# A change to a kernel

A Trainium2 kernel in Tile for eight cores. Each change is traced through the code before it is run; then its result is given, and at the end why.

## The inputs

From the reference program:

~~~python
kernel_name = 'mk_rec_standalone_d1_rec_9885f0'
~~~

The reference program's inputs, by name, type and shape, before any split over the cores:

~~~text
r_inputs: bfloat16 [4096, 201, 64]
L0_rec_att_bn_gamma: bfloat16 [192]
L0_rec_att_bn_beta: bfloat16 [192]
L0_rec_att_bn_mean: bfloat16 [192]
L0_rec_att_bn_var: bfloat16 [192]
L0_rec_att_W1: bfloat16 [192, 128]
L0_rec_att_b1: bfloat16 [128]
L0_rec_att_W2: bfloat16 [128, 64]
L0_rec_att_b2: bfloat16 [64]
L0_rec_att_W3: bfloat16 [64, 1]
L0_rec_att_b3: bfloat16 [1]
L0_rec_din_bn_gamma: bfloat16 [128]
L0_rec_din_bn_beta: bfloat16 [128]
L0_rec_din_bn_mean: bfloat16 [128]
L0_rec_din_bn_var: bfloat16 [128]
L0_rec_din_W1: bfloat16 [128, 200]
L0_rec_din_b1: bfloat16 [200]
L0_rec_din_W2: bfloat16 [200, 80]
L0_rec_din_b2: bfloat16 [80]
L0_rec_f_W: bfloat16 [80, 1]
L0_rec_f_b: bfloat16 [1]
~~~

## The kernel

This version passes the check below.

~~~python
from contextlib import ExitStack
import concourse.tile as tile
from concourse import bass, mybir
from concourse import dve_ops
BF = mybir.dt.bfloat16
F32 = mybir.dt.float32
ALU = mybir.AluOpType
ACTF = mybir.ActivationFunctionType
ENG = mybir.EngineType
NB = 512
BLK = 32
NBLK = NB // BLK
SL = 50
IB = 25
NI = NBLK * IB
CH = 4
NCH = NI // CH
G = 2
EPS = 0.001
SLOPE = 0.0003
XTB = 7
BIG = 3.4028234663852886e38
def input_shard_spec():
    return {"r_inputs": (("core_a", "core_b", "hbm"), None, None)}
def col(v):
    return v.rearrange("(p o) -> p o", o=1)
def kernel(tc, ins, outs):
    nc = tc.nc
    x = ins["r_inputs"]
    P = {k[len("L0_rec_"):]: v for k, v in ins.items() if k != "r_inputs"}
    out = outs[0]
    with ExitStack() as es:
        es.enter_context(nc.allow_non_contiguous_dma(reason="small parameter vectors"))
        es.enter_context(nc.allow_low_precision(reason="bf16 activations"))
        cst = es.enter_context(tc.sbuf_pool(name="cst", bufs=1))
        xnp = es.enter_context(tc.sbuf_pool(name="xn", bufs=10))
        xtp = es.enter_context(tc.sbuf_pool(name="xt", bufs=XTB))
        h1p = es.enter_context(tc.sbuf_pool(name="h1", bufs=3))
        h2p = es.enter_context(tc.sbuf_pool(name="h2", bufs=9))
        aip = es.enter_context(tc.sbuf_pool(name="ai", bufs=2))
        map_ = es.enter_context(tc.sbuf_pool(name="ma", bufs=3))
        psp = es.enter_context(tc.psum_pool(name="psp", bufs=1))
        pa = [psp.tile([128, 512], F32, name=f"pa{r}") for r in range(2)]
        pb = psp.tile([128, 2, 512], F32, name="pb")
        p2 = [psp.tile([128, 512], F32, name=f"p2{q}") for q in range(2)]
        zw = psp.tile([128, 512], F32, name="zw")
        px = psp.tile([128, 512], F32, name="px")
        es.enter_context(tc.manual_schedule(engines={ENG.PE, ENG.Activation, ENG.DVE, ENG.Pool}))
        xn, xt = [None] * NBLK, [None] * NBLK
        def xsrc(k):
            return x[k * BLK:(k + 1) * BLK, 0:200, :].rearrange("b (j s) d -> b j (s d)", j=4)
        def load(k):
            xn[k] = xnp.tile([128, SL * 64], BF, name="xn")
            nc.sync.dma_start(out=xn[k][:], in_=xsrc(k))
        def flip(k):
            xt[k] = xtp.tile([128, IB, 128], BF, name="xt")
            nc.sync.dma_start_transpose(out=xt[k][:], in_=xn[k][:])
        def row(v):
            return v.rearrange("(o p) -> o p", o=1)
        def twice(v):
            return v.unsqueeze(0).to_broadcast([2] + list(v.shape))
        cuts = [0, 8, 16, IB]
        pieces = list(zip(cuts, cuts[1:]))
        xn0 = [cst.tile([128, b - a, 128], BF, name=f"xn0{a}") for a, b in pieces]
        xt0 = [cst.tile([128, b - a, 128], BF, name=f"xt0{a}") for a, b in pieces]
        def load0(q):
            a, b = pieces[q]
            nc.sync.dma_start(out=xn0[q][:].rearrange("p i q -> p (i q)"), in_=xsrc(0)[:, :, a * 128:b * 128])
        vgv = cst.tile([2, 192], BF, name="vgv")
        vbm = cst.tile([2, 192], BF, name="vbm")
        w1 = cst.tile([128, 3, 128], BF, name="w1")
        news = cst.tile([128, 4, 64], BF, name="news")
        b1 = cst.tile([65, 128], BF, name="b1")
        nc.scalar.dma_start(out=vgv[1:2, :], in_=row(P["att_bn_var"]))
        nc.gpsimd.dma_start(out=vgv[0:1, :], in_=row(P["att_bn_gamma"]))
        load0(0)
        for r in range(2):
            (nc.scalar if r else nc.sync).dma_start(out=w1[r * 64:(r + 1) * 64],
                                                    in_=P["att_W1"].rearrange("(c p) h -> p c h", p=64))
        nc.gpsimd.dma_start(out=vbm[0:1, :], in_=row(P["att_bn_beta"]))
        nc.gpsimd.dma_start(out=vbm[1:2, :], in_=row(P["att_bn_mean"]))
        load0(1)
        nc.sync.dma_start(out=news[:], in_=x[:, 200, :].rearrange("(n p) d -> p n d", p=128))
        load0(2)
        nc.scalar.preload_act_table_set("sigmoid_and_others")
        for k in range(1, XTB):
            load(k)
            if k > 1:
                flip(k - 1)
        ident = cst.tile([128, 128], BF, name="ident")
        nc.vector.memset(ident[:], 1.0)
        nc.gpsimd.affine_select(out=ident[:], in_=ident[:], compare_op=ALU.is_equal, fill=0.0, base=0,
                                pattern=[[-1, 128]], channel_multiplier=1)
        nc.gpsimd.dma_start(out=b1[64:65, :], in_=row(P["att_b1"]))
        half = cst.tile([128, 3], F32, name="half")
        nc.vector.memset(half[:], -0.5)
        mask = cst.tile([128, BLK], BF, name="mask")
        nc.vector.memset(mask[:], 1.0)
        newst = cst.tile([65, NB + BLK], BF, name="newst")
        nc.vector.memset(newst[0:64, NB:NB + BLK], 0.0)
        nc.vector.memset(newst[64:65, :], 1.0)
        def flip0(q, parts):
            o = 0
            for bank, n, copy in parts:
                pt = bank[:].bitcast(BF).rearrange("p (i q) -> p i q", q=128)
                for i in range(n):
                    nc.tensor.transpose(pt[:, i, :], xn0[q][:, o + i, :], ident[:])
                copy(out=xt0[q][:, o:o + n, :], in_=pt[:, 0:n, :])
                o += n
        pv = zw[:, 0:64].bitcast(BF)
        av = [cst.tile([128, 3, 2], F32, name=f"av{q}") for q in range(2)]
        def columns(v, q):
            for c in range(3):
                for r in range(2):
                    nc.tensor.transpose(pv[r * 64:(r + 1) * 64, 6 * q + 2 * c:6 * q + 2 * c + 2],
                                        v[:, c * 64:(c + 1) * 64], ident[0:2, 0:2])
            nc.vector.tensor_copy(out=av[q][:], in_=pv[:, 6 * q:6 * q + 6].rearrange("p (c q) -> p c q", q=2))
        columns(vgv, 0)
        ve = cst.tile([128, 3], F32, name="ve")
        nc.vector.tensor_scalar(out=ve[:], in0=av[0][:, :, 1], scalar1=EPS, scalar2=None, op0=ALU.add)
        rs_ = [cst.tile([128, 2], F32, name="rs0"), cst.tile([128, 1], F32, name="rs1")]
        nc.gpsimd.tensor_tensor(out=rs_[0][:], in0=ve[:, 0:2], in1=half[:, 0:2], op=ALU.pow)
        nc.gpsimd.tensor_tensor(out=rs_[1][:], in0=ve[:, 2:3], in1=half[:, 2:3], op=ALU.pow)
        flip0(0, [(px, 8, nc.scalar.copy)])
        wg = cst.tile([128, 2, 128], F32, name="wg")
        for c in (1, 0):
            nc.vector.tensor_scalar(out=wg[:, c, :], in0=w1[:, c, :], scalar1=av[0][:, c, 0:1], scalar2=None,
                                    op0=ALU.mult)
        columns(vbm, 1)
        tb = cst.tile([128, 128], F32, name="tb")
        nc.vector.tensor_scalar(out=tb[:], in0=wg[:, 1, :], scalar1=rs_[0][:, 1:2], scalar2=None, op0=ALU.mult)
        aw = cst.tile([128, 128], BF, name="aw")
        nc.vector.scalar_tensor_tensor(out=aw[:], in0=wg[:, 0, :], scalar=rs_[0][:, 0:1], in1=tb[:],
                                       op0=ALU.mult, op1=ALU.subtract)
        sc = cst.tile([64, 3], F32, name="sc")
        nc.vector.tensor_mul(out=sc[:, 0:2], in0=rs_[0][0:64, :], in1=av[0][0:64, 0:2, 0])
        nc.vector.tensor_mul(out=sc[:, 2:3], in0=rs_[1][0:64, :], in1=av[0][0:64, 2:3, 0])
        bw = cst.tile([65, 128], BF, name="bw")
        sh = cst.tile([64, 3], F32, name="sh")
        shb = cst.tile([64, 3], BF, name="shb")
        nc.vector.tensor_mul(out=sh[:], in0=sc[:], in1=av[1][0:64, :, 1])
        nc.vector.tensor_sub(out=shb[:], in0=av[1][0:64, :, 0], in1=sh[:])
        nc.vector.scalar_tensor_tensor(out=bw[0:64, :], in0=w1[0:64, 2, :], scalar=sc[:, 2:3], in1=tb[0:64, :],
                                       op0=ALU.mult, op1=ALU.add)
        i32 = cst.tile([128, 32], BF, name="i32")
        nc.gpsimd.tensor_add(out=i32[:], in0=ident[:, 0:32], in1=ident[:, 64:96])
        ind = cst.tile([128, CH, 32, 4], BF, name="ind")
        for i in range(CH):
            nc.gpsimd.tensor_copy(out=ind[:, i, :, :], in_=i32[:].unsqueeze(2).to_broadcast([128, 32, 4]))
        flip0(1, [(p2[1], 8, nc.vector.tensor_copy)])
        pn = p2[0][0:64, 0:256].bitcast(BF)
        for n in range(4):
            nc.tensor.transpose(pn[:, n * 128:(n + 1) * 128], news[:, n, :], ident[:])
        nc.scalar.copy(out=newst[0:64, 0:NB], in_=pn)
        w2 = cst.tile([128, 64], BF, name="w2")
        b2 = cst.tile([128, 1], BF, name="b2")
        w3 = cst.tile([128, 2], BF, name="w3")
        b3 = cst.tile([128, 1], BF, name="b3")
        nc.gpsimd.dma_start(out=w2[:], in_=P["att_W2"][:, :])
        for r in range(2):
            nc.gpsimd.dma_start(out=b2[r * 64:(r + 1) * 64, :], in_=col(P["att_b2"]))
        nc.gpsimd.memset(w3[:], 0.0)
        for r in range(2):
            nc.gpsimd.dma_start(out=w3[r * 64:(r + 1) * 64, r:r + 1], in_=P["att_W3"][:, :])
        nc.gpsimd.dma_start(out=b3[:], in_=P["att_b3"].rearrange("(o q) -> o q", o=1).to_broadcast([128, 1]))
        nc.gpsimd.affine_select(out=mask[:], in_=mask[:], compare_op=ALU.is_ge, fill=0.0, base=0,
                                pattern=[[-4, BLK]], channel_multiplier=1)
        nc.gpsimd.affine_select(out=mask[:], in_=mask[:], compare_op=ALU.is_ge, fill=0.0, base=3,
                                pattern=[[4, BLK]], channel_multiplier=-1)
        b2f = cst.tile([128, 1], F32, name="b2f")
        nc.gpsimd.tensor_copy(out=b2f[:], in_=b2[:])
        b3f = cst.tile([128, 1], F32, name="b3f")
        nc.gpsimd.tensor_copy(out=b3f[:], in_=b3[:])
        CCG = ((0, 1), (1, 4), (4, 10), (10, 16))
        ccx = [cst.tile([128, b - a, BLK * 4], F32, name=f"ccx{a}") for a, b in CCG]
        ce = [cst.tile([128, 4, 128], BF, name=f"ce{q}") for q in range(4)]
        pc = zw
        def cc_of(k):
            q = [q for q, (a, b) in enumerate(CCG) if a <= k < b][0]
            return ccx[q][:, k - CCG[q][0], :]
        def batch_part():
            for c in range(3):
                nc.tensor.matmul(p2[0][64:65, 256:384], shb[:, c:c + 1], w1[0:64, c, :], start=c == 0, stop=c == 2)
            nc.vector.tensor_add(out=bw[64:65, :], in0=p2[0][64:65, 256:384], in1=b1[64:65, :])
            nc.tensor.matmul(pc[:], bw[:], newst[:, 0:NB], start=True, stop=True)
            spread(0, nc.vector.tensor_copy)
        def spread(q, copy):
            a, b = CCG[q]
            copy(out=ccx[q][:].rearrange("h k (b j) -> h (k b) j", j=4),
                 in_=pc[:, a * BLK:b * BLK].unsqueeze(2).to_broadcast([128, (b - a) * BLK, 4]))
        def by_rows(q, copy):
            for k in range(4 * q, 4 * q + 4):
                for r in range(2):
                    nc.tensor.matmul(px[r * 64:(r + 1) * 64, (k - 4 * q) * 128:(k - 4 * q + 1) * 128],
                                     newst[:, k * BLK:k * BLK + 64], bw[:], start=True, stop=True)
            copy(out=ce[q][:].rearrange("p k h -> p (k h)"), in_=px[:])
        dv = cst.tile([64, 4, 2], BF, name="dv")
        d1 = cst.tile([64, 2, 200], BF, name="d1")
        db1 = cst.tile([65, 200], BF, name="db1")
        d2 = [cst.tile([101, 2, 80], BF, name=f"d2{q}") for q in range(2)]
        fw = [cst.tile([80, 1], BF, name=f"fw{q}") for q in range(2)]
        fb = cst.tile([1, 1], BF, name="fb")
        dvv = cst.tile([64, 2], F32, name="dvv")
        dsc = cst.tile([64, 2], F32, name="dsc")
        dsh = cst.tile([64, 2], F32, name="dsh")
        dshb = cst.tile([64, 2], BF, name="dshb")
        du = cst.tile([128, 200], BF, name="du")
        dn = cst.tile([65, 200], BF, name="dn")
        fbf = cst.tile([1, 1], F32, name="fbf")
        a1 = [cst.tile([101, 2, NB], BF, name=f"a1{q}") for q in range(2)]
        a2 = [cst.tile([80, NB], BF, name=f"a2{q}") for q in range(2)]
        y = cst.tile([1, NB], BF, name="y")
        def head_load():
            for q, n in enumerate(("gamma", "beta", "mean", "var")):
                nc.gpsimd.dma_start(out=dv[:, q, :], in_=P["din_bn_" + n].rearrange("(c p) -> p c", p=64))
            nc.gpsimd.dma_start(out=d1[:], in_=P["din_W1"].rearrange("(c p) h -> p c h", p=64))
            nc.gpsimd.dma_start(out=db1[64:65, :], in_=row(P["din_b1"]))
            nc.gpsimd.dma_start(out=d2[0][0:100], in_=P["din_W2"].rearrange("(c p) h -> p c h", p=100))
            nc.gpsimd.dma_start(out=d2[0][100:101, 0, :], in_=row(P["din_b2"]))
            nc.gpsimd.dma_start(out=fw[0][:], in_=P["f_W"][:, :])
            nc.gpsimd.dma_start(out=fb[:], in_=col(P["f_b"]))
        def head_fold():
            g = nc.gpsimd
            g.tensor_scalar(out=dvv[:], in0=dv[:, 3, :], scalar1=EPS, scalar2=1.0, op0=ALU.add, op1=ALU.mult)
            g.tensor_tensor(out=dsc[:], in0=dvv[:], in1=half[0:64, 0:2], op=ALU.pow)
            g.tensor_mul(out=dsc[:], in0=dsc[:], in1=dv[:, 0, :])
            g.tensor_mul(out=dsh[:], in0=dsc[:], in1=dv[:, 2, :])
            g.tensor_sub(out=dshb[:], in0=dv[:, 1, :], in1=dsh[:])
            g.tensor_scalar(out=du[0:64, :], in0=d1[:, 0, :], scalar1=dsc[:, 0:1], scalar2=1.0,
                            op0=ALU.mult, op1=ALU.mult)
            g.tensor_scalar(out=dn[0:64, :], in0=d1[:, 1, :], scalar1=dsc[:, 1:2], scalar2=1.0,
                            op0=ALU.mult, op1=ALU.mult)
            g.dma_start(out=du[64:128, :], in_=du[0:64, :])
            g.tensor_scalar(out=d2[1][0:100], in0=d2[0][0:100], scalar1=-1.0, scalar2=1.0, op0=ALU.mult, op1=ALU.mult)
            g.tensor_scalar(out=fw[1][:], in0=fw[0][:], scalar1=-1.0, scalar2=1.0, op0=ALU.mult, op1=ALU.mult)
            g.memset(a1[0][:, 0, :], 1.0)
            g.tensor_copy(out=fbf[:], in_=fb[:])
        def head_bias():
            for c in range(2):
                nc.tensor.matmul(px[64:65, 0:200], dshb[:, c:c + 1], d1[:, c, :], start=c == 0, stop=c == 1)
            nc.vector.tensor_add(out=dn[64:65, :], in0=px[64:65, 0:200], in1=db1[64:65, :])
        def leaky(o0, o1, z, dve):
            if dve:
                nc.vector.tensor_scalar(out=o0, in0=z, scalar1=0.0, scalar2=None, op0=ALU.max)
                nc.vector.tensor_scalar(out=o1, in0=z, scalar1=-SLOPE, scalar2=0.0, op0=ALU.mult, op1=ALU.max)
            else:
                nc.scalar.activation(out=o0, in_=z, func=ACTF.Relu)
                nc.scalar.activation(out=o1, in_=z, func=ACTF.Relu, scale=-SLOPE)
        def head(lo, hi, banks, dve=(False, False, False)):
            s, n = slice(lo, hi), hi - lo
            for m in range(2):
                ms = slice(m * 100, (m + 1) * 100)
                pd = banks[m][0:100, 0:n]
                nc.tensor.matmul(pd, dn[:, ms], newst[:, s], start=True, stop=False)
                nc.tensor.matmul(pd, du[:, ms], ust[:, s], start=False, stop=True)
                leaky(a1[0][0:100, m, s], a1[1][0:100, m, s], pd, dve[m])
                yield
            pd = banks[2][0:80, 0:n]
            nc.tensor.matmul(pd, d2[0][0:101, 0, :], a1[0][0:101, 0, s], start=True, stop=False)
            nc.tensor.matmul(pd, d2[1][0:100, 0, :], a1[1][0:100, 0, s], start=False, stop=False)
            nc.tensor.matmul(pd, d2[0][0:100, 1, :], a1[0][0:100, 1, s], start=False, stop=False)
            nc.tensor.matmul(pd, d2[1][0:100, 1, :], a1[1][0:100, 1, s], start=False, stop=True)
            leaky(a2[0][:, s], a2[1][:, s], pd, dve[2])
            yield
            pd = banks[3][0:1, 0:n]
            for q in range(2):
                nc.tensor.matmul(pd, fw[q][:], a2[q][:, s], start=q == 0, stop=q == 1)
            nc.scalar.activation(out=y[:, s], in_=pd, func=ACTF.Sigmoid, bias=fbf[:, 0:1])
        ust = cst.tile([128, NB], BF, name="ust")
        h1s, h2s, mas, ais = {}, {}, {}, {}
        def xt_ap(k, rs, i, n):
            if k:
                return xt[k][rs, i:i + n, :]
            q = [q for q, (a, b) in enumerate(pieces) if a <= i < b][0]
            return xt0[q][rs, i - cuts[q]:i - cuts[q] + n, :]
        def xn_ap(k, i, r):
            o = i * 128 + r * 64
            if k:
                return xn[k][:, o:o + 64]
            q = [q for q, (a, b) in enumerate(pieces) if a <= i < b][0]
            return xn0[q][:, i - cuts[q], r * 64:(r + 1) * 64]
        def segs(c):
            i = c * CH
            while i < (c + 1) * CH:
                k = i // IB
                e = min((c + 1) * CH, (k + 1) * IB)
                yield k, i - k * IB, e - i, i - c * CH
                i = e
        def row_tile(bank, c, r, open_=False):
            rs = slice(r * 64, (r + 1) * 64)
            for k, i0, n, o in segs(c):
                nc.tensor.matmul(bank[:, o * 128:(o + n) * 128], aw[rs, :], xt_ap(k, rs, i0, n),
                                 start=o == 0, stop=not open_, skip_group_check=True)
        def batch_tile(c):
            for k, i0, n, o in segs(c):
                nc.tensor.matmul(pa[1][:, o * 128:(o + n) * 128], ce[k // 4][64:128, k % 4, :], ind[64:128, 0:n, :, :],
                                 start=False, stop=True, skip_group_check=True)
        def addrelu(o_ap, i_ap, c):
            for k, i0, n, o in segs(c):
                sl = slice(o * 128, (o + n) * 128)
                nc.vector.custom_op(
                    dve_ops.TENSOR_ADD_SAT,
                    out=o_ap[:, sl].rearrange("p (i q) -> p i q", q=128),
                    in0=i_ap[:, sl].rearrange("p (i q) -> p i q", q=128),
                    in1=cc_of(k).unsqueeze(1).to_broadcast([128, n, 128]), s0=BIG, s1=0.0)
        def l1(n, between=None):
            a, b = n * G, n * G + 1
            row_tile(pa[1], a, 1, True)
            row_tile(pa[0], a, 0)
            if between is None:
                batch_tile(a)
            row_tile(pb[:, 0, :], b, 0)
            row_tile(pb[:, 1, :], b, 1)
            if between is not None:
                between()
                batch_tile(a)
            ha = [h1p.tile([128, 512], BF, name=f"ha{r}") for r in range(2)]
            hb = h1p.tile([128, 2, 512], BF, name="hb")
            h1s[a] = [h[:] for h in ha]
            h1s[b] = [hb[:, r, :] for r in range(2)]
            nc.scalar.activation(out=ha[1][:], in_=pa[1][:], func=ACTF.Relu)
            addrelu(ha[0][:], pa[0][:], a)
            ss = list(segs(b))
            if len(ss) == 1:
                nc.vector.custom_op(
                    dve_ops.TENSOR_ADD_SAT,
                    out=hb[:].rearrange("p r (i q) -> p (r i) q", q=128),
                    in0=pb[:].rearrange("p r (i q) -> p (r i) q", q=128),
                    in1=cc_of(ss[0][0]).unsqueeze(1).to_broadcast([128, 2 * CH, 128]), s0=BIG, s1=0.0)
            else:
                for r in range(2):
                    addrelu(hb[:, r, :], pb[:, r, :], b)
        def l2(c):
            for r in range(2):
                nc.tensor.matmul(p2[c % 2][r * 64:(r + 1) * 64, :], w2[:], h1s[c][r], start=True, stop=True)
            h2s[c] = h2p.tile([128, CH * 128], BF, name="h2")
            nc.scalar.activation(out=h2s[c][:], in_=p2[c % 2][:], func=ACTF.Relu, bias=b2f[:, 0:1])
        def gate(k, lo, hi, v):
            if lo == 0:
                ais[k] = aip.tile([128, SL], F32, name="ai")
                mas[k] = {}
            m = map_.tile([128, 2 * (hi - lo), BLK], BF, name="ma" if hi - lo == IB else f"ma{lo}")
            a = ais[k][:, 2 * lo:2 * hi]
            nc.scalar.activation(out=a, in_=zw[:, k % 2 * 64 + 2 * lo:k % 2 * 64 + 2 * hi], func=ACTF.Sigmoid, bias=b3f[:, 0:1])
            v.tensor_tensor(out=m[:], in0=mask[:].unsqueeze(1).to_broadcast([128, 2 * (hi - lo), BLK]),
                            in1=a.unsqueeze(2).to_broadcast([128, 2 * (hi - lo), BLK]), op=ALU.mult)
            for i in range(lo, hi):
                mas[k][i] = m[:, 2 * (i - lo):2 * (i - lo) + 2, :]
        def l3(gi):
            k, i = divmod(gi, IB)
            c, o = divmod(gi, CH)
            for r in range(2):
                zo = k % 2 * 64 + 2 * i
                nc.tensor.matmul(zw[r * 64:(r + 1) * 64, zo:zo + 2],
                                 h2s[c][:, o * 128 + r * 64:o * 128 + (r + 1) * 64], w3[:],
                                 start=gi == 0, stop=True, skip_group_check=True)
        def wsum(k, i):
            for r in range(2):
                nc.tensor.matmul(zw[r * 64:(r + 1) * 64, 128:128 + BLK], xn_ap(k, i, r), mas[k][i][:, r, :],
                                 start=i == 0, stop=i == IB - 1, skip_group_check=True)
            if i == IB - 1:
                nc.vector.tensor_copy(out=ust[:, k * BLK:(k + 1) * BLK], in_=zw[:, 128:128 + BLK])
        zp = wp = 0
        ready = {}
        flipped = XTB - 1
        last = (NBLK - 1) * IB
        def gates(lim, most=10):
            nonlocal zp
            for _ in range(most):
                if zp >= min(lim * CH, NI) or (zp % IB == 0 and zp >= 2 * IB and wp <= (zp // IB - 2) * IB):
                    return
                l3(zp)
                zp += 1
                if zp % IB == 0 and zp < NI:
                    gate(zp // IB - 1, 0, IB, nc.gpsimd)
                    ready[zp // IB - 1] = rnd
                    return
        def sums(most):
            nonlocal wp
            for _ in range(most):
                if wp >= last or ready.get(wp // IB, rnd) + 1 >= rnd:
                    return
                wsum(*divmod(wp, IB))
                wp += 1
                if wp % IB == 0:
                    return
        NR = NCH // G
        heads = []
        for rnd in range(NR):
            g = rnd * G
            while flipped < min(NBLK, (g * CH) // IB + XTB):
                if flipped + 1 < NBLK:
                    load(flipped + 1)
                flip(flipped)
                flipped += 1
            if rnd == 0:
                def between():
                    batch_part()
                    by_rows(0, nc.scalar.copy)
                    flip0(2, [(p2[1], 8, nc.scalar.copy), (p2[0], 1, nc.scalar.copy)])
                l1(0, between)
                spread(1, nc.scalar.copy)
                continue
            l1(rnd)
            if rnd in (1, 2):
                spread(rnd + 1, nc.scalar.copy)
            if rnd in (3, 4, 5):
                by_rows(rnd - 2, nc.scalar.copy)
            if rnd == 6:
                head_load()
            if rnd == 12:
                head_fold()
            if rnd == 16:
                head_bias()
            if wp >= 8 * IB and not heads:
                heads.append(head(0, 8 * BLK, [px] * 4))
            if wp >= 13 * IB and len(heads) == 1:
                heads.append(head(8 * BLK, 13 * BLK, [px] * 4))
            if heads and rnd % 2 == 0:
                next(heads[-1], None)
            lim = g - 2 * G
            if zp < NI and zp // IB < min(zp + 10, lim * CH) // IB:
                sums(min(13, IB - 1 - wp % IB))
                gates(lim)
            else:
                gates(lim)
                sums(13)
            for c in range(g - G, g):
                l2(c)
        rnd = NR
        for h in heads:
            for _ in h:
                pass
        gates(NCH - 2 * G, 25)
        for c in range(NCH - G, NCH):
            l2(c)
        gates(NCH - G, 25)
        assert last < zp < NI
        cut = zp - last
        gate(NBLK - 1, 0, cut, nc.vector)
        rnd += 3
        while wp < last:
            sums(25)
        gates(NCH, 25)
        assert zp == NI
        gate(NBLK - 1, cut, IB, nc.vector)
        for i in range(IB):
            wsum(NBLK - 1, i)
        done = 13 * BLK
        for _ in head(done, NB, [pa[0], pa[1], pb[:, 0, :], pb[:, 1, :]], (True, False, True)):
            pass
        every = cst.tile([1, 8, NB], BF, name="every")
        with tc.collective(replica_groups=[list(range(8))], shared_outs=[every[:]], sems=1) as co:
            (recv,) = co.sems
            inc = co.remote_dma_broadcast_einops(every[:], y[:], remote_sem=recv, repeat="R p f -> S p R f")
            co.wait_inc(recv, inc, acquire=[every[:]])
        nc.sync.dma_start(out=out[:, :].rearrange("(p f) o -> p (f o)", p=1), in_=every[:].rearrange("p r f -> p (r f)"))
~~~

## The check

Each version is built for the chip and then run in the instruction-level simulator with its race detector on. The run must end, and the outputs must be finite and agree with the reference within bounds. A version can fail by a data race, a semaphore race, a deadlock, NaN or inf, wrong values, a read of memory that it has not written, or a refusal by the build. The simulator fills memory that was never written with NaN and refuses most reads of bytes that still belong to an earlier tile. Tile gives a tile its slot at its first write; tiles of one tag take their slots in the order in which the code first writes them, while other ready work may be reordered; a deadlock over slots is found when the kernel is built.

## Change 1, to the kernel above

~~~diff
--- before.py
+++ after.py
@@ -79,8 +79,8 @@
                                                     in_=P["att_W1"].rearrange("(c p) h -> p c h", p=64))
         nc.gpsimd.dma_start(out=vbm[0:1, :], in_=row(P["att_bn_beta"]))
         nc.gpsimd.dma_start(out=vbm[1:2, :], in_=row(P["att_bn_mean"]))
+        nc.sync.dma_start(out=news[:], in_=x[:, 200, :].rearrange("(n p) d -> p n d", p=128))
         load0(1)
-        nc.sync.dma_start(out=news[:], in_=x[:, 200, :].rearrange("(n p) d -> p n d", p=128))
         load0(2)
         nc.scalar.preload_act_table_set("sigmoid_and_others")
         for k in range(1, XTB):
@@ -127,6 +127,10 @@
             nc.vector.tensor_scalar(out=wg[:, c, :], in0=w1[:, c, :], scalar1=av[0][:, c, 0:1], scalar2=None,
                                     op0=ALU.mult)
         columns(vbm, 1)
+        pn = p2[0][0:64, 0:256].bitcast(BF)
+        for n in range(4):
+            nc.tensor.transpose(pn[:, n * 128:(n + 1) * 128], news[:, n, :], ident[:])
+        nc.scalar.copy(out=newst[0:64, 0:NB], in_=pn)
         tb = cst.tile([128, 128], F32, name="tb")
         nc.vector.tensor_scalar(out=tb[:], in0=wg[:, 1, :], scalar1=rs_[0][:, 1:2], scalar2=None, op0=ALU.mult)
         aw = cst.tile([128, 128], BF, name="aw")
@@ -147,21 +151,15 @@
         ind = cst.tile([128, CH, 32, 4], BF, name="ind")
         for i in range(CH):
             nc.gpsimd.tensor_copy(out=ind[:, i, :, :], in_=i32[:].unsqueeze(2).to_broadcast([128, 32, 4]))
-        flip0(1, [(p2[1], 8, nc.vector.tensor_copy)])
-        pn = p2[0][0:64, 0:256].bitcast(BF)
-        for n in range(4):
-            nc.tensor.transpose(pn[:, n * 128:(n + 1) * 128], news[:, n, :], ident[:])
-        nc.scalar.copy(out=newst[0:64, 0:NB], in_=pn)
         w2 = cst.tile([128, 64], BF, name="w2")
         b2 = cst.tile([128, 1], BF, name="b2")
-        w3 = cst.tile([128, 2], BF, name="w3")
+        w3 = cst.tile([128, 1], BF, name="w3")
         b3 = cst.tile([128, 1], BF, name="b3")
         nc.gpsimd.dma_start(out=w2[:], in_=P["att_W2"][:, :])
         for r in range(2):
             nc.gpsimd.dma_start(out=b2[r * 64:(r + 1) * 64, :], in_=col(P["att_b2"]))
-        nc.gpsimd.memset(w3[:], 0.0)
         for r in range(2):
-            nc.gpsimd.dma_start(out=w3[r * 64:(r + 1) * 64, r:r + 1], in_=P["att_W3"][:, :])
+            nc.gpsimd.dma_start(out=w3[r * 64:(r + 1) * 64, :], in_=P["att_W3"][:, :])
         nc.gpsimd.dma_start(out=b3[:], in_=P["att_b3"].rearrange("(o q) -> o q", o=1).to_broadcast([128, 1]))
         nc.gpsimd.affine_select(out=mask[:], in_=mask[:], compare_op=ALU.is_ge, fill=0.0, base=0,
                                 pattern=[[-4, BLK]], channel_multiplier=1)
@@ -178,10 +176,11 @@
         def cc_of(k):
             q = [q for q, (a, b) in enumerate(CCG) if a <= k < b][0]
             return ccx[q][:, k - CCG[q][0], :]
-        def batch_part():
+        def batch_part(second):
             for c in range(3):
                 nc.tensor.matmul(p2[0][64:65, 256:384], shb[:, c:c + 1], w1[0:64, c, :], start=c == 0, stop=c == 2)
             nc.vector.tensor_add(out=bw[64:65, :], in0=p2[0][64:65, 256:384], in1=b1[64:65, :])
+            second()
             nc.tensor.matmul(pc[:], bw[:], newst[:, 0:NB], start=True, stop=True)
             spread(0, nc.vector.tensor_copy)
         def spread(q, copy):
@@ -291,9 +290,10 @@
             for k, i0, n, o in segs(c):
                 nc.tensor.matmul(bank[:, o * 128:(o + n) * 128], aw[rs, :], xt_ap(k, rs, i0, n),
                                  start=o == 0, stop=not open_, skip_group_check=True)
-        def batch_tile(c):
+        def batch_tile(c, r):
+            rs = slice(r * 64, (r + 1) * 64)
             for k, i0, n, o in segs(c):
-                nc.tensor.matmul(pa[1][:, o * 128:(o + n) * 128], ce[k // 4][64:128, k % 4, :], ind[64:128, 0:n, :, :],
+                nc.tensor.matmul(pa[r][:, o * 128:(o + n) * 128], ce[k // 4][rs, k % 4, :], ind[rs, 0:n, :, :],
                                  start=False, stop=True, skip_group_check=True)
         def addrelu(o_ap, i_ap, c):
             for k, i0, n, o in segs(c):
@@ -303,23 +303,26 @@
                     out=o_ap[:, sl].rearrange("p (i q) -> p i q", q=128),
                     in0=i_ap[:, sl].rearrange("p (i q) -> p i q", q=128),
                     in1=cc_of(k).unsqueeze(1).to_broadcast([128, n, 128]), s0=BIG, s1=0.0)
-        def l1(n, between=None):
+        def l1(n, lim, between=None):
             a, b = n * G, n * G + 1
-            row_tile(pa[1], a, 1, True)
-            row_tile(pa[0], a, 0)
-            if between is None:
-                batch_tile(a)
-            row_tile(pb[:, 0, :], b, 0)
-            row_tile(pb[:, 1, :], b, 1)
-            if between is not None:
-                between()
-                batch_tile(a)
+            e = 1 - n % 2
+            row_tile(pa[e], a, e, True)
+            row_tile(pa[1 - e], a, 1 - e)
             ha = [h1p.tile([128, 512], BF, name=f"ha{r}") for r in range(2)]
             hb = h1p.tile([128, 2, 512], BF, name="hb")
             h1s[a] = [h[:] for h in ha]
             h1s[b] = [hb[:, r, :] for r in range(2)]
-            nc.scalar.activation(out=ha[1][:], in_=pa[1][:], func=ACTF.Relu)
-            addrelu(ha[0][:], pa[0][:], a)
+            if between is None:
+                batch_tile(a, e)
+                gates(1 - e, lim, 12)
+                row_tile(pb[:, 1 - e, :], b, 1 - e)
+                row_tile(pb[:, e, :], b, e)
+            else:
+                between(lambda: [row_tile(pb[:, r, :], b, r) for r in range(2)])
+                batch_tile(a, e)
+            gates(e, lim, 5)
+            nc.scalar.activation(out=ha[e][:], in_=pa[e][:], func=ACTF.Relu)
+            addrelu(ha[1 - e][:], pa[1 - e][:], a)
             ss = list(segs(b))
             if len(ss) == 1:
                 nc.vector.custom_op(
@@ -337,43 +340,50 @@
             nc.scalar.activation(out=h2s[c][:], in_=p2[c % 2][:], func=ACTF.Relu, bias=b2f[:, 0:1])
         def gate(k, lo, hi, v):
             if lo == 0:
-                ais[k] = aip.tile([128, SL], F32, name="ai")
+                ais[k] = aip.tile([128, IB, 2], F32, name="ai")
                 mas[k] = {}
-            m = map_.tile([128, 2 * (hi - lo), BLK], BF, name="ma" if hi - lo == IB else f"ma{lo}")
-            a = ais[k][:, 2 * lo:2 * hi]
-            nc.scalar.activation(out=a, in_=zw[:, k % 2 * 64 + 2 * lo:k % 2 * 64 + 2 * hi], func=ACTF.Sigmoid, bias=b3f[:, 0:1])
-            v.tensor_tensor(out=m[:], in0=mask[:].unsqueeze(1).to_broadcast([128, 2 * (hi - lo), BLK]),
-                            in1=a.unsqueeze(2).to_broadcast([128, 2 * (hi - lo), BLK]), op=ALU.mult)
+            n = hi - lo
+            m = map_.tile([128, n, 2, BLK], BF, name="ma" if n == IB else f"ma{lo}")
+            for r in range(2):
+                o = k % 2 * 32
+                nc.scalar.activation(out=ais[k][:, lo:hi, r], in_=(zw, px)[r][:, o + lo:o + hi], func=ACTF.Sigmoid,
+                                     bias=b3f[:, 0:1])
+            v.tensor_tensor(out=m[:].rearrange("p i r b -> p (i r) b"),
+                            in0=mask[:].unsqueeze(1).to_broadcast([128, 2 * n, BLK]),
+                            in1=ais[k][:, lo:hi, :].rearrange("p i r -> p (i r)").unsqueeze(2)
+                            .to_broadcast([128, 2 * n, BLK]), op=ALU.mult)
             for i in range(lo, hi):
-                mas[k][i] = m[:, 2 * (i - lo):2 * (i - lo) + 2, :]
-        def l3(gi):
+                mas[k][i] = m[:, i - lo, :, :]
+        def l3(gi, r):
             k, i = divmod(gi, IB)
             c, o = divmod(gi, CH)
-            for r in range(2):
-                zo = k % 2 * 64 + 2 * i
-                nc.tensor.matmul(zw[r * 64:(r + 1) * 64, zo:zo + 2],
-                                 h2s[c][:, o * 128 + r * 64:o * 128 + (r + 1) * 64], w3[:],
-                                 start=gi == 0, stop=True, skip_group_check=True)
+            rs = slice(r * 64, (r + 1) * 64)
+            zo = k % 2 * 32 + i
+            nc.tensor.matmul((zw, px)[r][:, zo:zo + 1], h2s[c][rs, o * 128:(o + 1) * 128], w3[rs, :],
+                             start=gi == 0 or r == 1, stop=True, skip_group_check=True)
         def wsum(k, i):
             for r in range(2):
-                nc.tensor.matmul(zw[r * 64:(r + 1) * 64, 128:128 + BLK], xn_ap(k, i, r), mas[k][i][:, r, :],
+                nc.tensor.matmul(zw[r * 64:(r + 1) * 64, 64:64 + BLK], xn_ap(k, i, r), mas[k][i][:, r, :],
                                  start=i == 0, stop=i == IB - 1, skip_group_check=True)
             if i == IB - 1:
-                nc.vector.tensor_copy(out=ust[:, k * BLK:(k + 1) * BLK], in_=zw[:, 128:128 + BLK])
-        zp = wp = 0
+                nc.vector.tensor_copy(out=ust[:, k * BLK:(k + 1) * BLK], in_=zw[:, 64:64 + BLK])
+        zp = [0, 0]
+        wp = 0
         ready = {}
         flipped = XTB - 1
         last = (NBLK - 1) * IB
-        def gates(lim, most=10):
-            nonlocal zp
+        def gates(r, lim, most):
             for _ in range(most):
-                if zp >= min(lim * CH, NI) or (zp % IB == 0 and zp >= 2 * IB and wp <= (zp // IB - 2) * IB):
+                z = zp[r]
+                if z >= min(lim * CH, NI) or (z % IB == 0 and z >= 2 * IB and wp <= (z // IB - 2) * IB):
                     return
-                l3(zp)
-                zp += 1
-                if zp % IB == 0 and zp < NI:
-                    gate(zp // IB - 1, 0, IB, nc.gpsimd)
-                    ready[zp // IB - 1] = rnd
+                l3(z, r)
+                zp[r] += 1
+                if zp[r] % IB == 0 and zp[r] < NI:
+                    if zp[1 - r] >= zp[r]:
+                        k = zp[r] // IB - 1
+                        gate(k, 0, IB, nc.gpsimd)
+                        ready[k] = rnd
                     return
         def sums(most):
             nonlocal wp
@@ -385,6 +395,7 @@
                 if wp % IB == 0:
                     return
         NR = NCH // G
+        HEADS = (0, 7 * BLK, 12 * BLK)
         heads = []
         for rnd in range(NR):
             g = rnd * G
@@ -394,14 +405,15 @@
                 flip(flipped)
                 flipped += 1
             if rnd == 0:
-                def between():
-                    batch_part()
+                def between(second):
+                    batch_part(second)
                     by_rows(0, nc.scalar.copy)
-                    flip0(2, [(p2[1], 8, nc.scalar.copy), (p2[0], 1, nc.scalar.copy)])
-                l1(0, between)
+                    flip0(1, [(p2[1], 8, nc.scalar.copy)])
+                l1(0, 0, between)
+                flip0(2, [(p2[1], 8, nc.scalar.copy), (p2[0], 1, nc.scalar.copy)])
                 spread(1, nc.scalar.copy)
                 continue
-            l1(rnd)
+            l1(rnd, g - 2 * G)
             if rnd in (1, 2):
                 spread(rnd + 1, nc.scalar.copy)
             if rnd in (3, 4, 5):
@@ -412,42 +424,42 @@
                 head_fold()
             if rnd == 16:
                 head_bias()
-            if wp >= 8 * IB and not heads:
-                heads.append(head(0, 8 * BLK, [px] * 4))
-            if wp >= 13 * IB and len(heads) == 1:
-                heads.append(head(8 * BLK, 13 * BLK, [px] * 4))
-            if heads and rnd % 2 == 0:
+            if len(heads) < 2 and wp * BLK >= HEADS[len(heads) + 1] * IB:
+                heads.append(head(HEADS[len(heads)], HEADS[len(heads) + 1], [px] * 4))
+            elif heads:
                 next(heads[-1], None)
-            lim = g - 2 * G
-            if zp < NI and zp // IB < min(zp + 10, lim * CH) // IB:
-                sums(min(13, IB - 1 - wp % IB))
-                gates(lim)
-            else:
-                gates(lim)
-                sums(13)
             for c in range(g - G, g):
                 l2(c)
+            print('DBG', rnd, zp, wp)
+            sums(10)
+        for h in heads:
+            assert next(h, None) is None
         rnd = NR
-        for h in heads:
-            for _ in h:
-                pass
-        gates(NCH - 2 * G, 25)
+        for r in range(2):
+            gates(r, NCH - 2 * G, 25)
+        for _ in range(4):
+            if min(zp) < (NCH - 2 * G) * CH:
+                rnd += 1
+                sums(25)
+                for r in range(2):
+                    gates(r, NCH - 2 * G, 25)
+        assert min(zp) == (NCH - 2 * G) * CH
+        cut = (NCH - 2 * G) * CH - last
+        gate(NBLK - 1, 0, cut, nc.vector)
         for c in range(NCH - G, NCH):
             l2(c)
-        gates(NCH - G, 25)
-        assert last < zp < NI
-        cut = zp - last
-        gate(NBLK - 1, 0, cut, nc.vector)
         rnd += 3
-        while wp < last:
-            sums(25)
-        gates(NCH, 25)
-        assert zp == NI
-        gate(NBLK - 1, cut, IB, nc.vector)
+        for c in range(NCH - 2 * G, NCH, G):
+            for r in range(2):
+                gates(r, c + G, 25)
+            gate(NBLK - 1, cut, cut + G * CH, nc.vector)
+            for _ in range(2):
+                sums(25)
+            assert wp == last
+            cut += G * CH
         for i in range(IB):
             wsum(NBLK - 1, i)
-        done = 13 * BLK
-        for _ in head(done, NB, [pa[0], pa[1], pb[:, 0, :], pb[:, 1, :]], (True, False, True)):
+        for _ in head(HEADS[-1], NB, [pa[0], pa[1], pb[:, 0, :], pb[:, 1, :]], (True, False, True)):
             pass
         every = cst.tile([1, 8, NB], BF, name="every")
         with tc.collective(replica_groups=[list(range(8))], shared_outs=[every[:]], sems=1) as co:
~~~

### Trace

1. Hunks in order.
   - The `news` load moves ahead of `load0(1)` on the sync queue.
   - The `pn` transposes (`p2[0]`) and the `newst` copy move up. `flip0(1)` moves into `between`.
   - `w3` shrinks to [128, 1] and its memset goes.
   - `batch_part(second)` runs `pb` row tiles between the `bw` add and the `pc` matmul.
   - `batch_tile(c, r)` now picks `pa[r]` and partitions `rs`.
   - `l1` alternates `e` and calls `gates` inside.
   - `gate` and `l3` split the logits: r=0 to `zw`, r=1 to `px`. `wsum` moves to `zw` columns 64:96.
   - `zp` becomes a pair. `gates(r, lim, most)` replaces the old form.
   - The main loop runs `l1`, a head step, `l2`, a print, then `sums(10)`. The tail is rewritten.

2. Startup. `newst[0:64, 0:NB]` is written by the copy from `pn` before `batch_part` reads it. `news` has one DMA writer, traced before the transposes. Round 0 uses i=0..7 (piece 0, `flip0(0)`). Round 1 uses i=8..15 (piece 1, flipped in `between`). Written before read.

3. `w3`. The removed memset zeroed the off-diagonal column. Now both halves of the only column are written by the two DMAs, so no byte stays unwritten. `l3` multiplies `h2s[c][rs, o*128:(o+1)*128]` (K=64, M=128) by `w3[rs, :]` (N=1), giving logit (q, i, r), the old value at column 2i+r. `ais` [128, IB, 2] matches. Legal shapes.

4. `batch_tile(a, e)` with e=0 reads `ce[...][0:64]` and `ind[0:64]`. `by_rows` writes both halves of `ce`, and `i32` holds ones on partitions 0–31 and 64–95. That closes the new operand.

5. Does `gates` keep pace with `l2`? Each round makes 2 chunks, 8 groups. `gates(1 - e, lim, 12)` then `gates(e, lim, 5)` run, and each returns when `zp[r] % IB == 0`. Odd rounds give r=1 the 12, even rounds give r=0 the 12. Written as (z0, z1):
   - rnd 3, cap 8: (5, 8). rnd 4: (16, 13). rnd 5: (21, 24). rnd 6: (25, 25), gate 0.
   - rnd 7: (30, 37). rnd 8: (42, 42). rnd 9: (47, 50). rnd 10: (50, 55), gate 1.
   - rnd 11: (55, 67). rnd 12: (67, 72). rnd 13: (72, 75). rnd 14: (75, 80), gate 2.
   - From there the pattern repeats: 25 groups per 4 rounds, against 32 produced. The boundary return discards the rest of the 12.

6. Does `sums` block it too? `wp` is 10 at rnd 8, 25 at rnd 10, 50 at rnd 14, 75 at rnd 18. The test `wp <= (z // IB - 2) * IB` at z=75 compares 45 with 25, and does not fire. The pace of step 5 stands.

7. What holds the backlog? `h2p` has `bufs=9`, unchanged. `l2(c)` writes `h2s[c]` on ScalarE, so its slot must come from tile c-9, released after its last `l3` reads for both r.
   - rnd 18: (100, 105), `l2(34)` needs chunk 25, groups 100..103. For r=0 these come in rnd 19.
   - rnd 19: (105, 117). rnd 20: (117, 122); `l2(38)` needs chunk 29, groups 116..119, r=0 reaching them by rnd 21.
   - rnd 21: (122, 125); `l2(40)` needs chunk 31, groups 124..127. For r=0: rnd 22 stops at 125, rnd 23 reaches 130.

8. Can one late round be absorbed? At rnd 18 ScalarE stalls at `l2(34)`, but the PE can go on into rnd 19: `pa` was drained by the relu and add of rnd 18, ahead of `l2(34)` in program order. So rnd 19's `l3` is reachable, and that lag alone is no cycle.

9. At rnd 21 the lag is two rounds. `l2(40)`'s activation waits for `l3(125..127, 0)`, which sits in rnd 23 on the PE. Before it on the PE stands rnd 22's `l2(42)`, whose matmul writes `p2[42 % 2]` = `p2[0]`, the bank that `l2(40)`'s activation still has to read. That matmul waits for the activation; the activation waits for a slot freed by an `l3` behind that matmul. `manual_schedule` names PE and Activation, so program order is the order to expect on both; the ScalarE and PE queues start matmuls and activations in that order. Also, rnd 22's relu of `pa` queues behind the stuck activation, so rnd 23's `row_tile` cannot start either. The wait closes on itself.

10. Does a Python assert stop the trace first? After rnd 49: (297, 300), `wp` 270. At rnd=50: (300, 325). The four retries give (325, 325), (350, 350), (375, 375), (384, 384), with `wp` 275, 300, 325, 350. `min(zp) == 384` holds. Then `cut` = 9, the `sums` calls take `wp` to 375, and `assert wp == last` holds. `assert next(h, None) is None` cannot fail, since the yields give None. Tracing finishes.

11. A second fault: `by_rows(rnd - 2, ...)` at rounds 3, 4, 5 still writes all 512 columns of `px`. r=1 logits 0..7 enter `px` columns 0..7 in rnd 3, and `by_rows(1)` follows at once; gate 0 reads those columns only in rnd 6. `head(..., [px] * 4)` also writes from column 0. These would give finite wrong weights.

12. Weighing. The `px` overwrite would show only in compared outputs. The slot cycle over the 9 `h2` buffers follows from fixed counts and needs no unlucky timing; it is met when the build assigns slots, before any value is computed. The forecast is a deadlock, met at rnd 21 over `h2`, with the logits overwritten in `px` as the fault behind it.

Verdict before the run: it deadlocks (chance of passing: 2 in 100).

### Result

The version deadlocked.

~~~text
concourse.bass_interp.DeadlockException: Deadlock detected!
Tile h2_1140 (needed by I-1141, InstActivation from kernel.py::340) is waiting for a slot of tag 'h2' (without tag= or offset=, a tile's tag is its name) of pool 'h2' (bufs=9); all of that tag's slots are held by h2_1032, h2_1036, h2_1079, h2_1083, h2_1136, h2_937, h2_941, h2_989, h2_993.
Tile xn_1153 (needed by I-1154, InstDMACopy from kernel.py::54) is waiting for a slot of tag 'xn' (without tag= or offset=, a tile's tag is its name) of pool 'xn' (bufs=10); all of that tag's slots are held by xn_155, xn_159, xn_163, xn_167, xn_286, xn_422, xn_557, xn_709, xn_860, xn_995.
If the tiles on a line above must be live at the same time, raise bufs= for their tag or give some of them another tag.
Core 0, ins I-1182, InstActivation from kernel.py::324 deadlocked waiting for instruction I-1141, InstActivation from kernel.py::340 to start in instruction I-1182
Core 0, ins I-1188, InstActivation from kernel.py::340 deadlocked waiting for instruction I-1141, InstActivation from kernel.py::340 to start in instruction I-1188
Core 0, ins I-1188, InstActivation from kernel.py::340 deadlocked waiting for instruction I-1182, InstActivation from kernel.py::324 to start in instruction I-1188
Core 0, ins I-1189, InstMatmult from kernel.py::338 deadlocked waiting for instruction I-1141, InstActivation from kernel.py::340 to complete in instruction I-1189
Core 0, ins I-1190, InstMatmult from kernel.py::338 deadlocked waiting for instruction I-1141, InstActivation from kernel.py::340 to complete in instruction I-1190
Core 0, ins I-1190, InstMatmult from kernel.py::338 deadlocked waiting for instruction I-1189, InstMatmult from kernel.py::338 to start in instruction I-1190
Core 0, ins I-1192, InstActivation from kernel.py::340 deadlocked waiting for instruction I-1189, InstMatmult from kernel.py::338 to complete in instruction I-1192
[cut]
~~~

## Trying a fix

Steps 5 and 9 found this: `h2_1140` is l2(40)'s output, its activation I-1141 lacks one of 9 slots, and I-1189 is a matmul of `l2` waiting for I-1141. A repair must keep the budget lost at `gates`' boundary return. Step 11's `px` overwrites, `head_bias` included, need mending too.

~~~diff
--- before.py
+++ after.py
@@ -189,9 +189,10 @@
                  in_=pc[:, a * BLK:b * BLK].unsqueeze(2).to_broadcast([128, (b - a) * BLK, 4]))
         def by_rows(q, copy):
+            bank = p2[1] if q else px
             for k in range(4 * q, 4 * q + 4):
                 for r in range(2):
-                    nc.tensor.matmul(px[r * 64:(r + 1) * 64, (k - 4 * q) * 128:(k - 4 * q + 1) * 128],
+                    nc.tensor.matmul(bank[r * 64:(r + 1) * 64, (k - 4 * q) * 128:(k - 4 * q + 1) * 128],
                                      newst[:, k * BLK:k * BLK + 64], bw[:], start=True, stop=True)
-            copy(out=ce[q][:].rearrange("p k h -> p (k h)"), in_=px[:])
+            copy(out=ce[q][:].rearrange("p k h -> p (k h)"), in_=bank[:])
         dv = cst.tile([64, 4, 2], BF, name="dv")
         d1 = cst.tile([64, 2, 200], BF, name="d1")
@@ -237,6 +238,6 @@
         def head_bias():
             for c in range(2):
-                nc.tensor.matmul(px[64:65, 0:200], dshb[:, c:c + 1], d1[:, c, :], start=c == 0, stop=c == 1)
-            nc.vector.tensor_add(out=dn[64:65, :], in0=px[64:65, 0:200], in1=db1[64:65, :])
+                nc.tensor.matmul(p2[0][64:65, 0:200], dshb[:, c:c + 1], d1[:, c, :], start=c == 0, stop=c == 1)
+            nc.vector.tensor_add(out=dn[64:65, :], in0=p2[0][64:65, 0:200], in1=db1[64:65, :])
         def leaky(o0, o1, z, dve):
             if dve:
@@ -385,5 +386,4 @@
                         gate(k, 0, IB, nc.gpsimd)
                         ready[k] = rnd
-                    return
         def sums(most):
             nonlocal wp
@@ -426,5 +426,5 @@
                 head_bias()
             if len(heads) < 2 and wp * BLK >= HEADS[len(heads) + 1] * IB:
-                heads.append(head(HEADS[len(heads)], HEADS[len(heads) + 1], [px] * 4))
+                heads.append(head(HEADS[len(heads)], HEADS[len(heads) + 1], [px[:, 64:512]] * 4))
             elif heads:
                 next(heads[-1], None)
~~~

Without the return, zp at rnd 21 is (149, 152), and `l2(40)` and `l2(41)` need both at 132; rnd 49 gives (373, 375) against 356. `wp` reaches 300 in rnd 44, so the second head takes its four steps in rounds 46 to 49, just in time. Heads use `px` columns 64 to 287, clear of logits in 0 to 56. The risks are that exact head count and an unseen complaint about mixed groups in `px`; both look smaller than the closed faults. Chance of passing: 85 in 100.

The patched version passed the check.

The run confirms that the patch as a whole passes; no hunk was tested alone, and the patched version was not run on a chip. It cures the fault. It gives up the pause after a gate and `px` for late `by_rows`, which now shares `p2[1]` with `l2`. Larger quotas could also restore the rate, so "must keep the budget" is too strong. "`h2_1140` is l2(40)'s output" is false: it is `l2(35)`'s. The message shows it: the ten held `xn` tiles end with `load(12)` of rnd 16, so `xn_1153` is `load(13)` of rnd 19, and `h2_1140`, numbered just before it, is the second output of rnd 18. Step 11 does not name `head_bias`.

## Why change 1 failed

The 9 slots of tag `h2` run out because the slower half advances 25 groups per four rounds against the 32 that `l2` makes. Before the change, 10 per round took three rounds per 25, against 24 made, and both halves advanced together.

At rnd 18 `zp` is (100, 105). `l2(35)` needs the slot of chunk 26, groups 104..107. Half 0 does 104 in rnd 19 and 105..107 only in rnd 20. In rnd 19, ahead of those on the PE, stand `l2(37)`'s matmuls, which write `p2[1]`, still unread by `l2(35)`'s activation. That closes the cycle, before `l2(40)` is reached.

The rule comes from the task's slot order and the message: a slot's next writer needs the old tile's last read to be reachable. A few more slots would only postpone the deadlock, since 7 groups are lost per four rounds; the pool would have to hold the backlog that builds up over all 50 rounds (not run).

On a chip. The build stops while the instructions are being ordered, so no program exists and nothing reaches a chip.

The trace in hindsight. The forecast was right. Step 5's rate decided it, with the slot and `p2` cycle of step 9.

Step 7 tests `l2(34)`, `l2(38)` and `l2(40)` and skips odd chunks. Step 9's "At rnd 21 the lag is two rounds" and step 12's "met at rnd 21" name the place wrongly: two rounds are already reached at rnd 18 by `l2(35)`, so the bank is `p2[1]` and the blocked matmuls are `l2(37)`'s, not "`l2(42)`". Step 8's absorption holds for `l2(34)` but not for `l2(35)` of the same round.

Step 11's `px` overwrite was not run by itself. The patched version lacks it: `by_rows` uses `p2[1]` from its second call on, heads use `px[:, 64:512]`, and `head_bias` uses `p2[0]`.

The trace misses a further fault that its own numbers show. With `wp` at 270 after rnd 49, the test for the second head, which needs 300, never holds, so that head is never made and `y` columns 224 to 383 are never written. The restored rate mends this too.

To carry over. When a change splits or re-quotas the consumer of a rotating tile, tabulate produced and released counts per round for every tile, odd and even, against `bufs`, and find the first reuse whose releasing read stands behind a blocked instruction.
